# A change to a kernel

A Trainium2 kernel in raw Bass. Each change is traced through the code before it is run; then its result is given, and at the end why.

## The inputs

From the reference program:

~~~python
kernel_name = 'mk_prb_d1_jaxref_r4_8826d1'
_drawn_inputs = setup_inputs
def setup_inputs(seed: int=0):
    np.random.seed(seed)
    _w = jnp.asarray
    def _L0_attn_setup():
        import jax, jax.numpy as jnp
        import numpy as np
        DT_RANK = 64
        D_STATE = 16
        DIM_INNER = 256
        IN_FEATURES = 256
        def _combine(c1, c2):
            a1, b1 = c1
            a2, b2 = c2
            return (a1 * a2, a2 * b1 + b2)
        key = jax.random.key(seed)
        ks = jax.random.split(key, 4)
        B, L = (4, 512)
        x = jax.random.normal(ks[0], (B, L, IN_FEATURES), dtype=jnp.float32)
        W_deltaBC = jax.random.normal(ks[1], (DT_RANK + 2 * D_STATE, IN_FEATURES), dtype=jnp.float32) / np.sqrt(IN_FEATURES)
        W_dt = jax.random.normal(ks[2], (DIM_INNER, DT_RANK), dtype=jnp.float32) / np.sqrt(DT_RANK)
        b_dt = jax.random.normal(ks[3], (DIM_INNER,), dtype=jnp.float32) * 0.01
        A_log = jnp.log(jnp.tile(jnp.arange(1, D_STATE + 1, dtype=jnp.float32), (DIM_INNER, 1)))
        D_param = jnp.ones((DIM_INNER,), dtype=jnp.float32)
        return {'x': x, 'W_deltaBC': W_deltaBC, 'W_dt': W_dt, 'b_dt': b_dt, 'A_log': A_log, 'D_param': D_param}
    _L0_attn_in = _L0_attn_setup()
    def _L0_ffn_setup():
        import jax, jax.numpy as jnp
        import numpy as np
        B, S, H, E, K, F = (4, 512, 256, 8, 128, 1024)
        key = jax.random.key(seed)
        k0, k1, k2, k3 = jax.random.split(key, 4)
        sc = lambda d: 1.0 / np.sqrt(d).astype(np.float32)
        return {'x': jax.random.normal(k0, (B, S, H), jnp.float32), 'Wg': jax.random.normal(k1, (E, H), jnp.float32) * sc(H), 'W1': jax.random.normal(k2, (E, H, F), jnp.float32) * sc(H), 'b1': jnp.zeros((E, F), jnp.float32), 'W2': jax.random.normal(k3, (E, F, H), jnp.float32) * sc(F), 'b2': jnp.zeros((E, H), jnp.float32)}
    _L0_ffn_in = _L0_ffn_setup()
    _d = {'L0_attn_x': _L0_attn_in['x'], 'L0_attn_W_deltaBC': _L0_attn_in['W_deltaBC'], 'L0_attn_W_dt': _L0_attn_in['W_dt'], 'L0_attn_b_dt': _L0_attn_in['b_dt'], 'L0_attn_A_log': _L0_attn_in['A_log'], 'L0_attn_D_param': _L0_attn_in['D_param'], 'L0_ffn_Wg': _L0_ffn_in['Wg'], 'L0_ffn_W1': _L0_ffn_in['W1'], 'L0_ffn_b1': _L0_ffn_in['b1'], 'L0_ffn_W2': _L0_ffn_in['W2'], 'L0_ffn_b2': _L0_ffn_in['b2']}
    _x0 = _d['L0_attn_x']
    _d['L0_attn_x'] = jax.random.normal(jax.random.fold_in(jax.random.key(seed), 1), (32, 512, 256), dtype=_x0.dtype)
    del _x0
    return _d
def setup_inputs(seed=0):
    import zlib
    import numpy as np
    out = dict(_drawn_inputs(seed))
    spreads = {'L0_attn_D_param': (1.0, 0.2), 'L0_ffn_b1': (0.0, 0.8), 'L0_ffn_b2': (0.0, 0.764)}
    factors = {'L0_attn_b_dt': 8.0}
    for name, (base, spread) in spreads.items():
        noise = np.random.default_rng([zlib.crc32(name.encode()), seed]).standard_normal(out[name].shape)
        drawn = base * np.exp(spread * noise) if base else spread * noise
        out[name] = jnp.asarray(drawn.astype(out[name].dtype))
    for name, factor in factors.items():
        out[name] = (out[name] * factor).astype(out[name].dtype)
    return out
~~~

## The kernel

This version passes the check below. Parts that the changes do not touch are left out, as marked.

~~~python
import numpy as np
import concourse.bass as bass
from concourse import mybir
from contextlib import ExitStack
F32 = mybir.dt.float32
BF16 = mybir.dt.bfloat16
F32R = mybir.dt.float32r
U32 = mybir.dt.uint32
I32 = mybir.dt.int32
ALU = mybir.AluOpType
ACT = mybir.ActivationFunctionType
AX = mybir.AxisListType
P = 128
NB, T, D = 32, 512, 256
R, N = 64, 16
# ... lines 16 to 27 stand in the diff
LATE = 6
EPS = 1e-5
GATE = 4
# ... lines 31 to 35 left out
def wait(eng, sem, value):
    if not (isinstance(value, int) and value <= 0):
        eng.wait_ge(sem, value)
def there(index, count):
    return not isinstance(index, int) or 0 <= index < count
def build(nc, x, wdbc, wdt, bdt, alog, dpar, wg, w1, b1, w2, b2, out):
    ctx = ExitStack()
    with ctx:
        def sb(name, shape, dt=F32):
            return ctx.enter_context(nc.sbuf_tensor(name, shape, dt))
        def bank(name):
            return ctx.enter_context(nc.psum_tensor(name, [P, 512], F32))
# ... lines 48 to 54 stand in the diff
        xn_tiles = xn_rows.rearrange("(b p c) d -> b p c d", p=P, c=TC)
        w1_tiles = w1.rearrange("e (c p) f -> e p c f", p=P)
        w2_tiles = w2.rearrange("e (c p) d -> e p c d", p=P)
        ident = sb("ident", [P, P])
        pick = sb("pick", [3 * 2 * N, 2 * N], BF16)
# ... lines 60 to 71 stand in the diff
        w2_sb = sb("w2_sb", [P, 2, FC, D])
        decay = sb("decay", [P, 2, STEPS, HC, T])
        xnt = sb("xnt", [P, 2, HC, T])
# ... lines 75 to 91 stand in the diff
        hid = sb("hid", [P, 2, FC, UT])
        og = sb("og", [P, 2, UB, D])
# ... lines 94 to 98 left out
        xtr = delta[:, :, :, :]
        hflat = hid[:, :, :, :].rearrange("p a f t -> p (a f t)")
        at = [0]
        def small(*shape):
            n = int(np.prod(shape))
            at[0] += n
            t = hflat[:, at[0] - n:at[0]]
            return t.rearrange("p (a b) -> p a b", a=shape[0]) if len(shape) == 2 else t.rearrange(
                "p (a b c) -> p a b c", a=shape[0], b=shape[1])
        probs = small(TC, NB, E)
        stats, mv = small(4, TC, 6), small(4, TC, 2)
# ... lines 110 to 118 stand in the diff
        row_f = sb("row_f", [P, 2])
        b2_f = prod[0:E, 1, 0, 0:D]
        b2_hi, b2_mid, b2_lo = (prod[0:E, 1, 1, i * D // 2:(i + 1) * D // 2].bitcast(BF16) for i in range(3))
        bank_b = bank("bank_b")
        bank_t = bank("bank_t")
        bank_x = ctx.enter_context(nc.psum_tensor("bank_x", [P, 2, HC * T], F32))
# ... lines 125 to 128 left out
        lg_banks = [bank_x[:, 1, 0:T], bank_x[:, 1, T:2 * T]]
        params_in = sem("params_in")
        b1_in = sem("b1_in")
        ident_made = sem("ident_made")
        pick_made = sem("pick_made")
# ... lines 134 to 140 stand in the diff
        b2_moved = sem("b2_moved")
# ... lines 142 to 150 left out
        last_chunk = sem("last_chunk")
# ... lines 152 to 158 stand in the diff
        lexp_done = sem("lexp_done")
# ... lines 160 to 163 left out
        round_op = sem("round_op")
        picks = sem("picks")
        picks_tr = sem("picks_tr")
        picks_done = sem("picks_done")
# ... lines 168 to 182 stand in the diff
        delta_done = sem("delta_done")
        du_done = sem("du_done")
# ... lines 185 to 195 stand in the diff
        y_added = sem("y_added")
# ... lines 197 to 202 left out
        gelu_done = sem("gelu_done")
        down_done = sem("down_done")
        og_done = sem("og_done")
# ... lines 206 to 211 stand in the diff
            return 1 if b == NB - 1 else 3
        def through(emit, count):
# ... lines 214 to 217 left out
        def _(sp):
            def held(sem, value):
                wait(sp, sem, value)
            def load_w1(e, par, free):
                held(up_done, free)
                sp.dma_start(w1_sb[:, par], w1_tiles[e]).then_inc(w1_in[par], 16)
# ... lines 224 to 229 stand in the diff
                    if b == NB:
                        load_w1(0, 0, 0)
                    if there(b, NB):
                        held(xn_done, b - 7)
                        held(last_chunk, b - 7)
                        sp.dma_start(xin[:, r], x_tiles[b]).then_inc(x_in[r], 16)
                    if there(b - 7, NB):
# ... lines 237 to 242 stand in the diff
            through(rows, NB // ROWS)
            held(b2_step, 5)
# ... lines 245 to 250 stand in the diff
                sp.dma_start(xr[:], xn_tiles[b]).then_inc(xr_in, 16)
            load_rows(2)
            def residual(part):
                rows = slice(part * UB, part * UB + UB)
# ... lines 255 to 285 stand in the diff
                for k in range(BU):
                    m, sl = k // SLOTS, k % SLOTS
                    u, b = j * BU + k, j * BODY + m
                    if not there(b, NB):
# ... lines 290 to 301 stand in the diff
                        continue
# ... lines 303 to 317 left out
        def _(pool):
            nc.gpsimd.memset(ident[:], 0.0).then_inc(ident_made, 1)
# ... lines 320 to 325 left out
            for part in range(3):
                pool.wait_ge(pick_made, part + 1)
# ... lines 328 to 336 stand in the diff
                        wait(pool, rows_out[i4], (b - 1) // 4 * 16)
                        wait(pool, xn_tr, b - 4)
                        pool.wait_ge(rstd_done, b)
                        nc.gpsimd.tensor_scalar(xno[:, i4, c], xin[:, (r - 1) % 8, c], rstd[:, i4, c:c + 1], shift[:, i4, c:c + 1],
                                                ALU.mult, ALU.add).then_inc(last_chunk, 1)
# ... lines 342 to 344 left out
                        nc.gpsimd.tensor_tensor(rstd[:, r % 4], vare[:, r % 4], neg_half[:], ALU.pow).then_inc(rstd_done, 1)
# ... lines 346 to 360 stand in the diff
                for i in range(UB):
# ... lines 362 to 365 left out
            def take_delta(nb, par):
                pool.wait_ge(sp_step, nb * 2)
                nc.gpsimd.tensor_tensor(delta[:, par], delta[:, par], zabs[:], ALU.add).then_inc(delta_done, 1)
            def take_du(nb, par, loaded):
# ... lines 370 to 382 stand in the diff
                wait(pool, scattered[w % 2][c], w // 2 * 16)
# ... lines 384 to 398 left out
            def main(j):
                for k in range(BU):
# ... lines 401 to 406 left out
                    for i in range(STEPS):
# ... lines 408 to 430 stand in the diff
                        if i in (1, 2) and there(u - 1, NU) and u < NU:
# ... lines 432 to 440 left out
                            add_y(NB - 1, NU)
# ... lines 442 to 452 stand in the diff
                    g, gq = q * 2 + r // GATE, r // GATE % 2
# ... lines 454 to 459 stand in the diff
                    if there(b - 1, NB):
# ... lines 461 to 468 left out
                    if there(b - 2, NB):
                        par = r % 2
                        act.wait_ge(xn_tr, b - 1)
                        if b in (4, 5):
# ... lines 473 to 499 stand in the diff
                wait(act, du_done, nb - 2)
                wait(act, decay_done, (nb - 2) * 2 * N)
                nc.scalar.activation(zabs[:, dt], bank_t[:], ACT.Abs, bias=bdt_sb[:, dt:dt + 1]).then_inc(z_taken, 1)
                nc.scalar.activation(delta[:, par, dt], bank_t[:], ACT.Relu, bias=bdt_sb[:, dt:dt + 1]).then_inc(z_taken, 1)
            def softplus_exp(nb):
                act.wait_ge(z_taken, nb * 4)
                nc.scalar.activation(zabs[:], zabs[:], ACT.Exp, scale=-1.0).then_inc(sp_step, 1)
            def softplus_ln(nb):
                act.wait_ge(sp_step, nb * 2 - 1)
# ... lines 509 to 517 stand in the diff
                wait(act, scan_done, free)
                for i in steps:
                    n = sl * STEPS + i
                    for dt in range(HC):
                        nc.scalar.activation(decay[:, par, i, dt, 1:T], delta[:, dpar_, dt, 1:T], ACT.Exp,
                                             scale=a_sb[:, dt, n:n + 1]).then_inc(decay_done, 1)
            def gelus(u, k, pair):
                if pair == 0:
                    wait(act, down_done, u - 1)
                act.wait_ge(up_done, u * 4 + pair + 1)
                for f in (2 * pair, 2 * pair + 1):
                    nc.scalar.activation(hid[:, k % 2, f], bank_l[(pair + k) % 2][:, (f % 2) * UT:(f % 2 + 1) * UT],
                                         ACT.Gelu_apprx_tanh, bias=b1_all[:, expert_of(u) * FC + f:expert_of(u) * FC + f + 1]).then_inc(gelu_done, 1)
            def take_xr(b, par, dt):
                act.wait_ge(xr_tr, (b - 2) * HC + dt + 1)
# ... lines 533 to 539 stand in the diff
                wait(act, up_done, used)
                nc.scalar.copy(ext[:, k % 2], bank_t[:].rearrange("p (c t) -> p c t", c=HC)).then_inc(ext_done, 1)
            def scale_og(w):
# ... lines 543 to 545 left out
                for i in range(UB):
                    wait(act, scattered[w % 2][i], w // 2 * 16)
                    nc.scalar.activation(og[:, w % 2, i], bank_l[(w + 1) % 2][:, i * D:(i + 1) * D], ACT.Copy,
                                         scale=gate_all[:, w * UB + i:w * UB + i + 1]).then_inc(og_done, 1)
            act.wait_ge(probs_tr, 2)
            nc.scalar.copy(work[:, 1], bank_l[1][:]).then_inc(work_in, 1)
# ... lines 552 to 559 stand in the diff
# ... lines 560 to 562 left out
            decays(0, 0, 0, 0, 1, range(STEPS))
            act.wait_ge(b1_in, 16)
# ... lines 565 to 570 stand in the diff
# ... lines 571 to 574 left out
                    for pair in range(FC // 2):
                        if there(v, NU):
                            gelus(v, v, pair)
                        if pair == 0 and sl == 2 and there(b, NB) and there(b + 1, NB):
# ... lines 579 to 586 stand in the diff
# ... lines 587 to 591 left out
                    if there(u + 1, NU):
                        nd = ((k + 1) // SLOTS) % 2
                        decays((k + 1) % 2, nd, (sl + 1) % SLOTS, u * 4, b + (2 if sl == 3 else 1),
                               range(STEPS - 1 if sl == 2 else STEPS))
# ... lines 596 to 608 stand in the diff
# ... lines 609 to 613 left out
# ... lines 614 to 620 stand in the diff
# ... lines 621 to 623 left out
            nc.vector.tensor_scalar(row_f[:, 1:2], row_f[:, 0:1], float(HALF * T), None, ALU.add).then_inc(row_made, 1)
# ... lines 625 to 636 left out
            def parameters():
                dve.wait_ge(params_in, 16 * 7)
                nc.vector.tensor_copy(b2_hi, b2_f).then_inc(b2_step, 1)
                dve.wait_ge(b2_step, 1)
                nc.vector.tensor_tensor(b2_f, b2_f, b2_hi, ALU.subtract).then_inc(b2_step, 1)
                dve.wait_ge(b2_step, 2)
                nc.vector.tensor_copy(b2_mid, b2_f).then_inc(b2_step, 1)
                dve.wait_ge(b2_step, 3)
# ... lines 645 to 654 stand in the diff
                    i4 = r % 4
                    g, gp = q * 2 + r // GATE, (r // GATE + 1) % 2
                    gq = 1 - gp
# ... lines 658 to 667 stand in the diff
# ... lines 668 to 697 left out
                    if there(b, NB):
                        dve.wait_ge(mv_done, b * TC + TC)
                        nc.vector.tensor_scalar(vare[:, i4], mv[:, i4, :, 1], EPS, None, ALU.add).then_inc(vare_done, 1)
# ... lines 701 to 706 left out
# ... lines 707 to 713 stand in the diff
                dve.wait_ge(round_op, last[half])
                nc.vector.tensor_scalar(idx_f[:, half], idx_u[:, half], row_f[:, half:half + 1], None,
                                        ALU.add).then_inc(picks, 1)
# ... lines 717 to 741 left out
            def main(j):
                for k in range(BU):
# ... lines 744 to 748 left out
                    for i in range(STEPS):
                        n = sl * STEPS + i
# ... lines 751 to 763 stand in the diff
                                                ALU.mult).then_inc(prod_done, 1)
            through(main, NJ)
        @block.tensor
        def _(pe):
# ... lines 768 to 774 left out
            def rows(q):
                for r in range(ROWS):
# ... lines 777 to 780 left out
                    if there(b, NB):
# ... lines 782 to 784 left out
                        for hc in range(HC):
                            for c in range(TC):
                                i = nc.tensor.transpose(tr_banks[par][:, hc, :].rearrange("p (r c) -> p c r", c=TC)[:, c],
# ... lines 788 to 822 stand in the diff
# ... lines 823 to 828 left out
            def turn_rows(b, dt):
                pe.wait_ge(xr_in, (b - 1) * 16)
                for c in range(TC):
                    o = nc.tensor.transpose(bank_t[:].rearrange("p (r c) -> p c r", c=TC)[:, c], xr[:, c, dt * P:(dt + 1) * P], ident[:])
                o.then_inc(xr_tr, 1)
# ... lines 834 to 850 stand in the diff
            def picks_lines(half):
                pe.wait_ge(picks, half + 1)
                nc.tensor.transpose(picks_bank[half][:, 0:P], idx_f[:, half], ident[:])
# ... lines 854 to 866 stand in the diff
# ... lines 867 to 890 left out
            def main(j):
                for k in range(BU):
# ... lines 893 to 895 left out
                    for q in range(2 * STEPS):
                        s = u * STEPS + q // 2
                        n = sl * STEPS + q // 2
# ... lines 899 to 925 stand in the diff
# ... lines 926 to 951 left out
                        if q == LATE:
# ... lines 953 to 960 stand in the diff
                                if not there(v + 1, NU):
                                    pe.wait_ge(yrow_done, b * 2 - 1)
# ... lines 963 to 969 stand in the diff
# ... lines 970 to 996 left out
~~~

## The check

Each version is built for the chip and then run in the instruction-level simulator with its race detector on. The run must end, and the outputs must be finite and agree with the reference within bounds. A version can fail by a data race, a semaphore race, a deadlock, NaN or inf, wrong values, a read of memory that it has not written, or a refusal by the build. The simulator fills memory that was never written with NaN and refuses most reads of bytes that still belong to an earlier tile.

## Change 1, to the kernel above

~~~diff
--- before.py
+++ after.py
@@ -16,12 +16,16 @@
 E, K, F = 8, 128, 1024
 TC, HC, FC = T // P, D // P, F // P
 BC = R + 2 * N
+PJ = E + BC
+SPLIT = P // N
+NG = NB // SPLIT
 HALF = NB // 2
 UB = 2
 UT = UB * K
 SLOTS = 4
 STEPS = N // SLOTS
 BODY = 4
+GP_STEP = 4
 BU = BODY * SLOTS
 NJ = NB // BODY
 NU = NB * SLOTS
@@ -48,7 +52,8 @@
         def sem(name):
             return ctx.enter_context(nc.semaphore(name))
         xn_rows = nc.dram_tensor("xn_rows", [NB * T, D], F32, kind="Internal").ap()
-        c_rows = nc.dram_tensor("c_rows", [NB, N, T], F32, kind="Internal").ap()
+        bc_rows = nc.dram_tensor("bc_rows", [NB, BC, T], F32, kind="Internal").ap()
+        b_rows = nc.dram_tensor("b_rows", [3, NB * N, T], BF16, kind="Internal").ap()
         x_tiles = x.rearrange("b (p c) d -> b p c d", p=P)
         out_rows = out.rearrange("b t d -> (b t) d")
         out_tiles = out.rearrange("b (p c) d -> b p c d", p=P)
@@ -60,12 +65,11 @@
         ones3 = sb("ones3", [3, P], BF16)
         neg_half = sb("neg_half", [P, TC])
         warm = sb("warm", [P, 1])
-        wdbc_sb = sb("wdbc_sb", [P, HC, BC])
+        wpj_sb = sb("wpj_sb", [P, HC, PJ])
         wdt_sb = sb("wdt_sb", [R, D])
         bdt_sb = sb("bdt_sb", [P, HC])
         a_sb = sb("a_sb", [P, HC, N])
         dpar_sb = sb("dpar_sb", [P, HC])
-        wg_sb = sb("wg_sb", [P, HC, E])
         b1_all = sb("b1_all", [P, E * FC])
         b2_all = sb("b2_all", [3, E * D], BF16)
         w1_sb = sb("w1_sb", [P, 2, HC, F])
@@ -75,17 +79,15 @@
         xr = sb("xr", [P, TC, D])
         delta = sb("delta", [P, 2, HC, T])
         du = sb("du", [P, 2, HC, T])
-        skip = sb("skip", [P, HC, T])
+        skip = sb("skip", [P, 2, HC, T])
         c_all = sb("c_all", [P, 2, STEPS, T])
         prod = sb("prod", [P, 4, HC, T])
         ysum = sb("ysum", [P, 2, HC, T])
         zabs = sb("zabs", [P, HC, T])
+        state = sb("state", [P, HC, T])
         yrow = sb("yrow", [P, 2, TC, D])
-        bc_all = sb("bc_all", [BC, T])
-        bc_hi = sb("bc_hi", [P, T], BF16)
-        bc_mid = sb("bc_mid", [P, T], BF16)
-        bc_lo = sb("bc_lo", [P, T], BF16)
-        bc_rest = sb("bc_rest", [P, T])
+        rank = sb("rank", [R, T])
+        b_parts = sb("b_parts", [P, 3, 2, T], BF16)
         bcs = sb("bcs", [3 * 2 * N, 2, T], BF16)
         ex = sb("ex", [P, 2, UB, D])
         ext = sb("ext", [P, 2, HC, UT])
@@ -110,9 +112,9 @@
         lsh, lexp = small(2, TC * GATE, E), small(2, TC * GATE, E)
         vare, rstd, shift = (small(4, TC) for _ in range(3))
         lmax, lsum, lrec = (small(2, TC * GATE) for _ in range(3))
-        wg_wide = small(HC * GATE, GATE * E)
-        lgt = small(1, T)[0:GATE * E, 0]
         work = prod[:, 0, :, :]
+        proj = prod[0:PJ, 2:4, :, :].rearrange("p a b t -> p (a b) t")
+        b_whole = ysum[:, :, :, :].rearrange("p a b t -> p (a b) t")
         vals, idx_f = small(2, K), small(2, K)
         idx_u = small(2, K).bitcast(U32)
         row_i = sb("row_i", [P, 2], I32)
@@ -134,7 +136,7 @@
         row_made = sem("row_made")
         consts_set = sem("consts_set")
         zero_set = sem("zero_set")
-        wide_set = sem("wide_set")
+        stack_set = sem("stack_set")
         a_exp = sem("a_exp")
         a_made = sem("a_made")
         b2_step = sem("b2_step")
@@ -152,7 +154,8 @@
         xn_tr = sem("xn_tr")
         xnt_done = sem("xnt_done")
         logits_done = sem("logits_done")
-        lgt_done = sem("lgt_done")
+        proj_done = sem("proj_done")
+        proj_out = [sem(f"proj_out{i}") for i in range(4)]
         lg_tr = sem("lg_tr")
         lmax_done = sem("lmax_done")
         lsh_done = sem("lsh_done")
@@ -168,15 +171,13 @@
         xnt_in = [sem(f"xnt_in{i}") for i in range(2)]
         xr_in = sem("xr_in")
         xr_tr = sem("xr_tr")
-        bc_proj = sem("bc_proj")
         hi_done = sem("hi_done")
-        all_done = sem("all_done")
         rest_done = sem("rest_done")
         mid_done = sem("mid_done")
         lo_done = sem("lo_done")
-        hi_moved = sem("hi_moved")
-        lo_moved = sem("lo_moved")
-        mid_moved = sem("mid_moved")
+        parts_out = [sem(f"parts_out{i}") for i in range(2)]
+        rank_in = sem("rank_in")
+        b_in = [sem(f"b_in{i}") for i in range(2)]
         z_done = sem("z_done")
         z_taken = sem("z_taken")
         sp_step = sem("sp_step")
@@ -185,11 +186,11 @@
         skip_done = sem("skip_done")
         decay_done = sem("decay_done")
         b_ready = sem("b_ready")
-        c_out = sem("c_out")
         c_in = [sem(f"c_in{i}") for i in range(2)]
         bx_done = sem("bx_done")
         scan_done = sem("scan_done")
         prod_done = sem("prod_done")
+        gp_prod_done = sem("gp_prod_done")
         sum_done = sem("sum_done")
         y_tr = sem("y_tr")
         yrow_done = sem("yrow_done")
@@ -206,6 +207,12 @@
         scattered = [[sem(f"scattered{p}{i}") for i in range(UB)] for p in range(2)]
         def batch_of(u, i):
             return u // 64 * HALF + u % 8 * UB + i
+        def sums(s):
+            return s - (s + N - 1) // N
+        def gp_prods(s):
+            return (s + N - 1 - GP_STEP) // N
+        def dve_prods(s):
+            return s - gp_prods(s)
         def expert_of(u):
             return u // 8 % E
         def y_slot(b):
@@ -224,6 +231,26 @@
             def load_w2(e, par, free):
                 held(down_done, free)
                 sp.dma_start(w2_sb[:, par], w2_tiles[e]).then_inc(w2_in[par], 16)
+            def store_proj(b):
+                held(proj_done, b + 1)
+                sp.dma_start(bc_rows[b], proj[E:PJ, b % 4]).then_inc(proj_out[b % 4], 16)
+                sp.dma_start(b_whole[b % SPLIT * N:b % SPLIT * N + N, b // SPLIT],
+                             proj[E + R:E + R + N, b % 4]).then_inc(proj_out[b % 4], 16)
+            def store_parts(g):
+                for part, done in enumerate((hi_done, mid_done, lo_done)):
+                    held(done, g + 1)
+                    sp.dma_start(b_rows[part, g * P:(g + 1) * P, :], b_parts[:, part, g % 2]).then_inc(parts_out[g % 2], 16)
+            def load_b(nb, par, used):
+                g = (nb - 1) // SPLIT
+                held(parts_out[g % 2], (g // 2 + 1) * 48)
+                held(b_ready, used)
+                held(stack_set, 1)
+                for part in range(3):
+                    sp.dma_start(bcs[2 * N * part:2 * N * part + N, par],
+                                 b_rows[part, nb * N - N:nb * N, :]).then_inc(b_in[par], 16)
+            def load_rank(nb):
+                held(z_done, nb * 2 - 2)
+                sp.dma_start(rank[:], bc_rows[nb - 1, 0:R, :]).then_inc(rank_in, 16)
             def rows(q):
                 for r in range(ROWS):
                     b = q * ROWS + r
@@ -237,6 +264,10 @@
                         held(xn_done, b - 6)
                         held(last_chunk, b - 6)
                         sp.dma_start(xn_tiles[b - 7], xno[:, (b - 7) % 4]).then_inc(rows_out[(b - 7) % 4], 16)
+                    if there(b - 9, NB):
+                        store_proj(b - 9)
+                    if b in (3 * SPLIT + 3, 4 * SPLIT + 3):
+                        store_parts(b // SPLIT - 3)
                     if b in (8, 9):
                         held(xnt_done, b * 2 - 14)
                         sp.dma_start(xnt[:, b - 8], xtr[:, b - 8]).then_inc(xnt_in[b - 8], 16)
@@ -245,6 +276,11 @@
             for row, part in enumerate((b2_hi, b2_mid, b2_lo)):
                 sp.dma_start(b2_all[row:row + 1, :].rearrange("p (e d) -> p e d", e=E), part).then_inc(b2_moved, 16)
             load_w2(0, 0, 0)
+            store_proj(NB - 1)
+            for r in range(4):
+                held(proj_out[r], 32 * NB // 4)
+            load_rank(1)
+            load_b(1, 0, 0)
             def load_rows(b):
                 held(rows_out[b % 4], (b // 4 + 1) * 16)
                 held(xr_tr, (b - 2) * HC)
@@ -255,31 +291,18 @@
                 sp.dma_start(out[rows], x[rows]).then_inc(resid_out[part * UB // HALF], 16)
             for part in range(4):
                 residual(part)
-            def move_high(nb, par, used):
-                held(all_done, nb)
-                sp.dma_start(c_rows[nb - 1], bc_all[BC - N:BC, :]).then_inc(c_out, 16)
-                held(hi_done, nb)
-                held(b_ready, used)
-                sp.dma_start(bcs[0:32, par], bc_hi[64:96, :]).then_inc(hi_moved, 16)
-            def move_mid(nb, par):
-                held(mid_done, nb)
-                sp.dma_start(bcs[32:64, par], bc_mid[64:96, :]).then_inc(mid_moved, 16)
-            def move_low(nb, par):
-                held(lo_done, nb)
-                sp.dma_start(bcs[64:96, par], bc_lo[64:96, :]).then_inc(lo_moved, 16)
             def load_c(u):
-                held(c_out, (u // SLOTS + 1) * 16)
-                held(prod_done, (u - 1) * STEPS)
+                held(prod_done, dve_prods((u - 1) * STEPS))
+                held(gp_prod_done, gp_prods((u - 1) * STEPS))
                 first = u % SLOTS * STEPS
-                sp.dma_start(c_all[:, u % 2], c_rows[u // SLOTS:u // SLOTS + 1, first:first + STEPS, :]
+                sp.dma_start(c_all[:, u % 2], bc_rows[u // SLOTS:u // SLOTS + 1, R + N + first:R + N + first + STEPS, :]
                              .broadcast_to([P, STEPS, T])).then_inc(c_in[u % 2], 16)
-            move_high(1, 0, 0)
-            move_mid(1, 0)
-            move_low(1, 0)
             for r in range(4):
                 held(rows_out[r], 16 * NB // 4)
             held(xn_tr, NB)
             load_c(0)
+            for g in range(2, NG):
+                store_parts(g)
             for part in range(4, HALF // UB):
                 residual(part)
             def main(j):
@@ -290,12 +313,10 @@
                         continue
                     if there(u + 1, NU):
                         load_c(u + 1)
+                    if sl == 0 and there(b + 1, NB):
+                        load_rank(b + 2)
                     if sl == 1 and there(b + 1, NB):
-                        move_high(b + 2, (m + 1) % 2, b * N)
-                    if sl == 2 and there(b + 1, NB):
-                        move_mid(b + 2, (m + 1) % 2)
-                    if sl == 3 and there(b + 1, NB):
-                        move_low(b + 2, (m + 1) % 2)
+                        load_b(b + 2, (m + 1) % 2, b * N)
                     if sl == 2 and there(b + 3, NB):
                         load_rows(b + 3)
                     if sl != 0:
@@ -328,9 +349,20 @@
                 nc.gpsimd.affine_select(out=pick[:], in_=pick[:], compare_op=ALU.not_equal, fill=1.0,
                                         base=-32 * part, pattern=[[-1, 2 * N]],
                                         channel_multiplier=1).then_inc(pick_made, 1)
+            def split_rest(g):
+                pool.wait_ge(hi_done, g + 1)
+                nc.gpsimd.tensor_tensor(b_whole[:, g], b_whole[:, g], b_parts[:, 0, g % 2], ALU.subtract).then_inc(rest_done, 1)
+            def split_lo(g):
+                pool.wait_ge(mid_done, g + 1)
+                wait(pool, parts_out[g % 2], g // 2 * 48)
+                nc.gpsimd.tensor_tensor(b_parts[:, 2, g % 2], b_whole[:, g], b_parts[:, 1, g % 2], ALU.subtract).then_inc(lo_done, 1)
             def rows(q):
                 for r in range(ROWS):
                     b = q * ROWS + r
+                    if b in (2 * SPLIT + 1, 3 * SPLIT + 1, 4 * SPLIT + 1):
+                        split_rest(b // SPLIT - 2)
+                    if b in (2 * SPLIT + 3, 3 * SPLIT + 3, 4 * SPLIT + 3):
+                        split_lo(b // SPLIT - 2)
                     if there(b - 1, NB):
                         i4, c = (r - 1) % 4, TC - 1
                         pool.wait_ge(shift_done, b)
@@ -346,15 +378,6 @@
             through(rows, NB // ROWS)
             for r in range(4):
                 pool.wait_ge(rows_out[r], 16 * NB // 4)
-            def take_rest(nb):
-                pool.wait_ge(all_done, nb)
-                pool.wait_ge(hi_done, nb)
-                wait(pool, lo_done, nb - 1)
-                nc.gpsimd.tensor_tensor(bc_rest[0:BC, :], bc_all[:], bc_hi[0:BC, :], ALU.subtract).then_inc(rest_done, 1)
-            def take_lo(nb):
-                pool.wait_ge(mid_done, nb)
-                wait(pool, lo_moved, nb * 16 - 16)
-                nc.gpsimd.tensor_tensor(bc_lo[0:BC, :], bc_rest[0:BC, :], bc_mid[0:BC, :], ALU.subtract).then_inc(lo_done, 1)
             def gather(u):
                 wait(pool, ex_tr, u - 1)
                 pool.wait_ge(picks_done, 2 + u // 64 * 2)
@@ -370,13 +393,13 @@
                 pool.wait_ge(delta_done, nb)
                 pool.wait_ge(xnt_in[par], loaded)
                 nc.gpsimd.tensor_tensor(du[:, par], delta[:, par], xnt[:, par], ALU.mult).then_inc(du_done, 1)
-            take_rest(1)
-            take_lo(1)
             for v in range(2):
                 gather(v)
             take_delta(1, 0)
             take_du(1, 0, 16)
             gather(2)
+            split_rest(NG - 1)
+            split_lo(NG - 1)
             y_before = {}
             def scatter(w, c):
                 pool.wait_ge(og_done, w * UB + UB)
@@ -408,23 +431,27 @@
                         n = sl * STEPS + i
                         s = b * N + n
                         if there(b, NB):
-                            pool.wait_ge(prod_done, s + 1)
-                            if n == 0:
-                                pool.wait_ge(skip_done, b + 1)
+                            if n == GP_STEP:
+                                pool.wait_ge(scan_done, s + 1)
+                                pool.wait_ge(c_in[u % 2], (u // 2 + 1) * 16)
+                                wait(pool, sum_done, sums(s - 2))
+                                nc.gpsimd.tensor_tensor(prod[:, i], state[:], c_all[:, u % 2, i][:, None, :].broadcast_to([P, HC, T]),
+                                                        ALU.mult).then_inc(gp_prod_done, 1)
+                                pool.wait_ge(gp_prod_done, b + 1)
+                            else:
+                                pool.wait_ge(prod_done, dve_prods(s + 1))
+                            if n == 1:
                                 wait(pool, y_tr, b * 2 - 2)
-                                first = skip[:]
+                                first = prod[:, i - 1]
                             else:
-                                pool.wait_ge(sum_done, s)
+                                wait(pool, sum_done, sums(s))
                                 first = ysum[:, m % 2]
-                            nc.gpsimd.tensor_tensor(ysum[:, m % 2], first, prod[:, i], ALU.add).then_inc(sum_done, 1)
+                            if n > 0:
+                                nc.gpsimd.tensor_tensor(ysum[:, m % 2], first, prod[:, i], ALU.add).then_inc(sum_done, 1)
                         if sl == 3 and i == 0 and there(b, NB) and there(b + 1, NB):
                             take_delta(b + 2, (m + 1) % 2)
                             wait(pool, bx_done, b * N)
                             take_du(b + 2, (m + 1) % 2, (j * 2 + (m + 1) // 2 + 1) * 16)
-                        if sl == 1 and i == 0 and there(b, NB) and there(b + 1, NB):
-                            take_rest(b + 2)
-                        if sl == 2 and i == 1 and there(b, NB) and there(b + 1, NB):
-                            take_lo(b + 2)
                         if i == 0:
                             if there(u + 3, NU):
                                 gather(u + 3)
@@ -442,11 +469,20 @@
             through(main, NJ)
         @block.scalar
         def _(act):
-            for dst, src in ((wg_sb[:], wg.rearrange("(c p) e -> p c e", p=P)), (a_sb[:], alog), (b2_f, b2),
-                             (wdbc_sb[:], wdbc.rearrange("(c p) m -> p c m", p=P)), (wdt_sb[:], wdt),
+            for dst, src in ((wpj_sb[:, :, 0:E], wg.rearrange("(c p) e -> p c e", p=P)), (a_sb[:], alog), (b2_f, b2),
+                             (wpj_sb[:, :, E:PJ], wdbc.rearrange("(c p) m -> p c m", p=P)), (wdt_sb[:], wdt),
                              (bdt_sb[:], bdt), (dpar_sb[:], dpar)):
                 act.dma_start(dst, src).then_inc(params_in, 16)
             act.dma_start(b1_all[:], b1).then_inc(b1_in, 16)
+            def split_hi(g):
+                for r in range(4):
+                    act.wait_ge(proj_out[r], (g + 1) * SPLIT // 4 * 32)
+                wait(act, parts_out[g % 2], g // 2 * 48)
+                nc.scalar.copy(b_parts[:, 0, g % 2], b_whole[:, g]).then_inc(hi_done, 1)
+            def split_mid(g):
+                act.wait_ge(rest_done, g + 1)
+                wait(act, parts_out[g % 2], g // 2 * 48)
+                nc.scalar.copy(b_parts[:, 1, g % 2], b_whole[:, g]).then_inc(mid_done, 1)
             def rows(q):
                 for r in range(ROWS):
                     b = q * ROWS + r
@@ -454,6 +490,10 @@
                     if b == 5:
                         act.wait_ge(params_in, 16 * 7)
                         nc.scalar.activation(a_sb[:], a_sb[:], ACT.Exp).then_inc(a_exp, 1)
+                    if b in (2 * SPLIT, 3 * SPLIT, 4 * SPLIT):
+                        split_hi(b // SPLIT - 2)
+                    if b in (2 * SPLIT + 2, 3 * SPLIT + 2, 4 * SPLIT + 2):
+                        split_mid(b // SPLIT - 2)
                     if b == TURN0 + 2:
                         act.wait_ge(probs_tr, 1)
                         nc.scalar.copy(work[:, 0], bank_b[:]).then_inc(work_in, 1)
@@ -473,27 +513,19 @@
                             act.wait_ge(xnt_in[par], 16)
                         wait(act, logits_done, b - 3)
                         nc.scalar.copy(xtr[:, par], tr_banks[par]).then_inc(xnt_done, 2)
+                    if there(b - 3, NB):
+                        act.wait_ge(logits_done, b - 2)
+                        wait(act, proj_out[(r - 3) % 4], (b - 3) // 4 * 32)
+                        wait(act, lg_tr, (b - 3) // GATE)
+                        nc.scalar.copy(proj[:, (r - 3) % 4], lg_banks[(r - 3) % 2][0:PJ, :]).then_inc(proj_done, 1)
                     if r % GATE == 1 and there(g - 2, NB // GATE):
                         act.wait_ge(lsh_done, g - 1)
                         nc.scalar.activation(lexp[:, gq], lsh[:, gq], ACT.Exp).then_inc(lexp_done, 1)
             through(rows, NB // ROWS)
-            def take_bc(nb):
-                act.wait_ge(bc_proj, nb)
-                wait(act, rest_done, nb - 1)
-                wait(act, z_done, nb * 2 - 2)
-                wait(act, c_out, nb * 16 - 16)
-                nc.scalar.copy(bc_all[:], bank_t[0:BC, :]).then_inc(all_done, 1)
-                wait(act, hi_moved, nb * 16 - 16)
-                nc.scalar.copy(bc_hi[0:BC, :], bank_t[0:BC, :]).then_inc(hi_done, 1)
             def take_yrow(half, y):
                 act.wait_ge(y_tr, y * 2 + half + 1)
                 wait(act, y_added, (y - 1) * 16)
                 nc.scalar.copy(yrow[:, y % 2, 2 * half:2 * half + 2], bank_t[:].rearrange("p (c d) -> p c d", c=2)).then_inc(yrow_done, 1)
-            def take_mid(nb):
-                act.wait_ge(rest_done, nb)
-                wait(act, mid_moved, nb * 16 - 16)
-                wait(act, lo_done, nb - 1)
-                nc.scalar.copy(bc_mid[0:BC, :], bc_rest[0:BC, :]).then_inc(mid_done, 1)
             def take_z(nb, par, dt):
                 act.wait_ge(z_done, nb * 2 - 1 + dt)
                 wait(act, delta_done, nb - 1)
@@ -509,9 +541,9 @@
                 nc.scalar.activation(zabs[:], zabs[:], ACT.Ln, bias=1.0).then_inc(sp_step, 1)
             def skip_term(par, loaded, used):
                 act.wait_ge(xnt_in[par], loaded)
-                wait(act, sum_done, used)
+                wait(act, y_tr, used)
                 for dt in range(HC):
-                    i = nc.scalar.activation(skip[:, dt], xnt[:, par, dt], ACT.Copy, scale=dpar_sb[:, dt:dt + 1])
+                    i = nc.scalar.activation(skip[:, par, dt], xnt[:, par, dt], ACT.Copy, scale=dpar_sb[:, dt:dt + 1])
                 i.then_inc(skip_done, 1)
             def decays(par, dpar_, sl, free, nb, steps):
                 act.wait_ge(delta_done, nb)
@@ -533,7 +565,6 @@
                 if dt == 0:
                     act.wait_ge(du_done, b - 1)
                     act.wait_ge(skip_done, b - 1)
-                    act.wait_ge(bc_proj, b - 1)
                 nc.scalar.copy(xnt[:, par, dt], bank_t[:]).then_inc(xnt_in[par], 16 // HC)
             def take_ext(k, nu, used):
                 act.wait_ge(ex_tr, nu)
@@ -552,8 +583,6 @@
             act.wait_ge(a_made, 1)
             act.wait_ge(logits_done, NB)
             skip_term(0, 16, 0)
-            take_bc(1)
-            take_mid(1)
             for dt in range(HC):
                 take_z(1, 0, dt)
             softplus_exp(1)
@@ -565,6 +594,8 @@
             for pair in range(FC // 2):
                 gelus(0, 0, pair)
             take_ext(1, 2, 0)
+            split_hi(NG - 1)
+            split_mid(NG - 1)
             def main(j):
                 for k in range(BU):
                     m, sl = k // SLOTS, k % SLOTS
@@ -579,8 +610,6 @@
                             take_z(b + 2, (m + 1) % 2, 1)
                         if pair == 0 and 0 < b < NB and sl == y_slot(b):
                             take_yrow(0, b - 1)
-                        if pair == 1 and sl == 3 and there(b, NB) and there(b + 1, NB):
-                            skip_term((m + 1) % 2, (j * 2 + (m + 1) // 2 + 1) * 16, b * N + 1)
                         if pair == 0 and sl < HC and there(b, NB) and there(b + 2, NB):
                             take_xr(b + 2, m % 2, sl)
                         if pair == 2 and there(v + 1, NU):
@@ -596,13 +625,12 @@
                     if there(b, NB) and there(b + 1, NB):
                         if sl == 2:
                             softplus_ln(b + 2)
-                        if sl == 0:
-                            take_bc(b + 2)
                         if sl == 1:
-                            take_mid(b + 2)
                             take_z(b + 2, (m + 1) % 2, 0)
                     if 0 < b < NB and sl == y_slot(b):
                         take_yrow(1, b - 1)
+                    if sl == 3 and there(b, NB) and there(b + 1, NB):
+                        skip_term((m + 1) % 2, (j * 2 + (m + 1) // 2 + 1) * 16, b * 2)
                     if v == NU:
                         scale_og(NU - 1)
                     if u == NU:
@@ -614,7 +642,7 @@
         @block.vector
         def _(dve):
             nc.vector.memset(ones3[:], 1.0).then_inc(consts_set, 1)
-            nc.vector.memset(wg_wide, 0.0).then_inc(wide_set, 1)
+            nc.vector.memset(bcs[:], 0.0).then_inc(stack_set, 1)
             dve.wait_ge(row_made, 1)
             nc.vector.tensor_scalar(row_i[:, 1:2], row_i[:, 0:1], P - E, (T // E).bit_length() - 1, ALU.bitwise_and,
                                     ALU.logical_shift_left).then_inc(row_made, 1)
@@ -645,10 +673,6 @@
                 nc.vector.tensor_tensor(b2_f, b2_f, b2_mid, ALU.subtract).then_inc(b2_step, 1)
                 dve.wait_ge(b2_step, 4)
                 nc.vector.tensor_copy(b2_lo, b2_f).then_inc(b2_step, 1)
-                for hc in range(HC):
-                    for place in range(GATE):
-                        dve.wait_ge(wide_set, 1)
-                        nc.vector.tensor_copy(wg_wide[:, hc * GATE + place, place * E:(place + 1) * E], wg_sb[:, hc]).then_inc(wide_set, 1)
             def rows(q):
                 for r in range(ROWS):
                     b = q * ROWS + r
@@ -658,10 +682,6 @@
                     first = r % GATE == 1 and there(g - 2, NB // GATE)
                     second = r % GATE == 3 and there(g - 2, NB // GATE)
                     lg = bank_t[:, 0:TC * GATE * E].rearrange("p (a e) -> p a e", e=E)
-                    if r % GATE == 3 and there(g - 1, NB // GATE):
-                        dve.wait_ge(logits_done, g * GATE)
-                        wait(dve, lg_tr, g - 1)
-                        nc.vector.tensor_copy(lgt, lg_banks[gp][0:GATE * E, :]).then_inc(lgt_done, 1)
                     if first:
                         dve.wait_ge(lg_tr, g - 1)
                         nc.vector.reduce_max(lmax[:, gq], lg, axis=AX.X).then_inc(lmax_done, 1)
@@ -707,7 +727,10 @@
             def multiply_b(s, par, b):
                 dve.wait_ge(b_ready, s + 1)
                 dve.wait_ge(du_done, b + 1)
-                wait(dve, prod_done, s - 1)
+                if (s - 2) % N == GP_STEP:
+                    wait(dve, scan_done, s - 1)
+                else:
+                    wait(dve, prod_done, dve_prods(s - 1))
                 nc.vector.tensor_tensor(bank_x[:, s % 2].rearrange("p (c t) -> p c t", c=HC), du[:, par],
                                         bank_b[:][:, None, :].broadcast_to([P, HC, T]), ALU.mult).then_inc(bx_done, 1)
             def picks_numbered(half):
@@ -751,13 +774,20 @@
                         s = b * N + n
                         dve.wait_ge(decay_done, s * 2 + 2)
                         dve.wait_ge(bx_done, s + 1)
-                        nc.vector.tensor_tensor_scan(bank_x[:, s % 2], decay[:, k % 2, i].rearrange("p c t -> p (c t)"),
+                        if n == GP_STEP:
+                            wait(dve, gp_prod_done, b)
+                            into = state[:].rearrange("p c t -> p (c t)")
+                        else:
+                            into = bank_x[:, s % 2]
+                        nc.vector.tensor_tensor_scan(into, decay[:, k % 2, i].rearrange("p c t -> p (c t)"),
                                                      bank_x[:, s % 2], 0.0, ALU.mult, ALU.add).then_inc(scan_done, 1)
                         if there(s + 1, NB * N):
                             multiply_b(s + 1, par if n < N - 1 else 1 - par, b if n < N - 1 else b + 1)
                         if i == 0:
                             dve.wait_ge(c_in[u % 2], (u // 2 + 1) * 16)
-                        wait(dve, sum_done, s - 3)
+                        if n == GP_STEP:
+                            continue
+                        wait(dve, sum_done, sums(s - 2 if (s - 4) % N == 0 else s - 3))
                         dve.wait_ge(scan_done, s + 1)
                         nc.vector.tensor_tensor(prod[:, i], bank_x[:, s % 2].rearrange("p (c t) -> p c t", c=HC),
                                                 c_all[:, u % 2, i][:, None, :].broadcast_to([P, HC, T]),
@@ -788,35 +818,28 @@
                                                         xno[:, r % 4, c, hc * P:(hc + 1) * P], ident[:])
                         i.then_inc(xn_tr, 1)
                     if there(b - 1, NB):
-                        pp, place = (r - 1) % 2, (r - 1) % GATE
-                        lg = lg_banks[(r - 1) // GATE % 2]
+                        pp = (r - 1) % 2
                         pe.wait_ge(xnt_done, b * 2)
-                        if place == 0:
-                            wait(pe, lgt_done, q * 2 + (r - 1) // GATE - 1)
+                        wait(pe, proj_done, b - 2)
                         if b == 1:
-                            pe.wait_ge(wide_set, 1 + HC * GATE)
+                            pe.wait_ge(params_in, 16 * 7)
                         for hc in range(HC):
-                            i = nc.tensor.matmul(lg[0:GATE * E, :], wg_wide[:, hc * GATE + place], xtr[:, pp, hc],
-                                                 start=(place == 0 and hc == 0), stop=(place == GATE - 1 and hc == HC - 1))
+                            i = nc.tensor.matmul(lg_banks[pp][0:PJ, :], wpj_sb[:, hc], xtr[:, pp, hc],
+                                                 start=(hc == 0), stop=(hc == HC - 1))
                         i.then_inc(logits_done, 1)
                     g = q * 2 + r // GATE
                     if r % GATE == 1 and there(g - 1, NB // GATE):
-                        pe.wait_ge(lgt_done, g)
+                        pe.wait_ge(proj_done, g * GATE)
                         wait(pe, lsh_done, g - 1)
                         for c in range(TC):
-                            i = nc.tensor.transpose(bank_t[:, c * GATE * E:(c + 1) * GATE * E], lgt[:, c * P:(c + 1) * P],
-                                                    ident[0:GATE * E, 0:GATE * E])
+                            for place in range(GATE):
+                                i = nc.tensor.transpose(bank_t[:, (c * GATE + place) * E:(c * GATE + place + 1) * E],
+                                                        proj[0:E, place, c * P:(c + 1) * P], ident[0:E, 0:E])
                         i.then_inc(lg_tr, 1)
             through(rows, NB // ROWS)
-            def project(nb, par, loaded):
-                pe.wait_ge(xnt_in[par], loaded)
-                for hc in range(HC):
-                    i = nc.tensor.matmul(bank_t[0:BC, :], wdbc_sb[:, hc], xnt[:, par, hc],
-                                         start=(hc == 0), stop=(hc == HC - 1))
-                i.then_inc(bc_proj, 1)
             def expand(nb, dt):
-                pe.wait_ge(all_done, nb)
-                nc.tensor.matmul(bank_t[:], wdt_sb[:, dt * P:(dt + 1) * P], bc_all[0:R, :],
+                pe.wait_ge(rank_in, nb * 16)
+                nc.tensor.matmul(bank_t[:], wdt_sb[:, dt * P:(dt + 1) * P], rank[:],
                                  start=True, stop=True).then_inc(z_done, 1)
             def chosen_columns(k, count, taken):
                 pe.wait_ge(gathered[k % 2], count)
@@ -834,17 +857,17 @@
             def y_rows(par, half):
                 for c in (2 * half, 2 * half + 1):
                     for dt in range(HC):
-                        o = nc.tensor.transpose(bank_t[:, (c % 2) * D + dt * P:(c % 2) * D + (dt + 1) * P],
-                                                ysum[:, par, dt, :].rearrange("p (r c) -> p c r", c=TC)[:, c], ident[:])
+                        part = bank_t[:, (c % 2) * D + dt * P:(c % 2) * D + (dt + 1) * P]
+                        for term in (ysum, skip):
+                            o = nc.tensor.matmul(part, term[:, par, dt, :].rearrange("p (r c) -> p c r", c=TC)[:, c], ident[:],
+                                                 start=(term is ysum), stop=(term is skip), is_transpose=True)
                 o.then_inc(y_tr, 1)
             def spread_b(s, n, par):
                 wait(pe, bx_done, s)
                 nc.tensor.matmul(bank_b[:], pick[:, n:n + 1].broadcast_to([3 * 2 * N, P]), bcs[:, par],
                                  start=True, stop=True).then_inc(b_ready, 1)
-            def stack_whole(b):
-                pe.wait_ge(hi_moved, b * 16 + 16)
-                pe.wait_ge(mid_moved, b * 16 + 16)
-                pe.wait_ge(lo_moved, b * 16 + 16)
+            def stack_whole(par, count):
+                pe.wait_ge(b_in[par], count)
             pe.wait_ge(pick_made, 4)
             pe.wait_ge(consts_set, 2)
             pe.wait_ge(b2_moved, 16 * 3)
@@ -854,13 +877,11 @@
                 nc.tensor.transpose(picks_bank[half][:, P:2 * P], vals[:, half], ident[:]).then_inc(picks_tr, 1)
             probs_lines(1, bank_l[1], NB // GATE)
             picks_lines(0)
-            project(1, 0, 16)
-            pe.wait_ge(hi_done, 1)
             expand(1, 0)
             pe.wait_ge(z_taken, 2)
             expand(1, 1)
             pe.wait_ge(work_in, 2)
-            stack_whole(0)
+            stack_whole(0, 48)
             spread_b(0, 0, 0)
             pe.wait_ge(z_taken, 4)
             chosen_columns(0, 32, 0)
@@ -899,27 +920,22 @@
                         if there(b, NB):
                             if q % 2 == 0 and there(s + 1, NB * N):
                                 if n == N - 1:
-                                    stack_whole(b + 1)
+                                    stack_whole((m + 1) % 2, (j * 2 + (m + 1) // 2 + 1) * 48)
                                 spread_b(s + 1, (n + 1) % N, m % 2 if n < N - 1 else (m + 1) % 2)
                         if q == 0 and sl == 2 and there(b, NB) and there(b + 1, NB):
                             pe.wait_ge(z_taken, b * 4 + 6)
                             expand(b + 2, 1)
                         if q == 0 and 0 < b < NB and sl == y_slot(b):
-                            pe.wait_ge(sum_done, b * N)
+                            pe.wait_ge(sum_done, sums(b * N))
+                            pe.wait_ge(skip_done, b)
                             y_rows((m - 1) % 2, 0)
                         if q == 1 and sl < HC and there(b, NB) and there(b + 2, NB):
                             if sl == 0:
                                 wait(pe, yrow_done, b * 2 - 2)
-                            if sl == 1:
-                                pe.wait_ge(all_done, b + 2)
-                                pe.wait_ge(hi_done, b + 2)
                             turn_rows(b + 2, sl)
                         if q == 3 and there(v + 1, NU):
                             if sl < HC and there(b, NB) and there(b + 2, NB):
                                 pe.wait_ge(xnt_in[m % 2], (b // 2 + 1) * 16 + (sl + 1) * 16 // HC)
-                            if sl == 1 and there(b + 1, NB):
-                                pe.wait_ge(all_done, b + 2)
-                                pe.wait_ge(hi_done, b + 2)
                             if sl == 2 and there(b + 1, NB):
                                 pe.wait_ge(z_taken, b * 4 + 8)
                             if sl == y_slot(b) and there(b - 1, NB):
@@ -953,8 +969,6 @@
                             if there(v + 1, NU):
                                 pe.wait_ge(ext_done, v + 2)
                             if there(u, NU) and there(b + 1, NB):
-                                if sl == 0:
-                                    project(b + 2, (m + 1) % 2, (j * 2 + (m + 1) // 2 + 1) * 16)
                                 if sl == 1:
                                     expand(b + 2, 0)
                             if 0 < b < NB and sl == y_slot(b):
@@ -963,7 +977,8 @@
                                 y_rows((m - 1) % 2, 1)
                         if q in (5, 6) and u == NU:
                             pe.wait_ge(yrow_done, NB * 2 - 7 + q)
-                            pe.wait_ge(sum_done, NB * N)
+                            pe.wait_ge(sum_done, sums(NB * N))
+                            pe.wait_ge(skip_done, NB)
                             y_rows((NB - 1) % 2, q - 5)
             through(main, NJ)
 _NAMES = ["x", "wdbc", "wdt", "bdt", "alog", "dpar", "wg", "w1", "b1", "w2", "b2"]
~~~

### Trace

1. Hunks in order.
- Constants: `PJ`=104, `SPLIT`=8, `NG`=4, `GP_STEP`=4.
- DRAM: `c_rows` gives way to `bc_rows` and `b_rows`.
- SBUF: `wpj_sb` merges two weights. `skip` doubles. `state`, `rank`, `b_parts` are added, and `bc_*` go.
- Views: `proj` over `prod[0:104, 2:4]`, and `b_whole` over `ysum`.
- Semaphores: `stack_set`, `proj_done`, `proj_out`, `parts_out`, `rank_in`, `b_in`, `gp_prod_done`.
- Counters: `sums`, `gp_prods`, `dve_prods`.
- SP: `store_proj`, `store_parts`, `load_b`, `load_rank`; `load_c` reads `bc_rows`.
- Pool: `split_rest`, `split_lo`, one product per batch, and no sum at n=0.
- Scalar: `split_hi`, `split_mid`, a projection copy; `skip_term` moves.
- Vector: a `bcs` memset, the step-4 scan into `state`; the `lgt` copies go.
- PE: 104-row projection, 8-row transposes, `y_rows` summing two transposes, `project` gone.

2. Space, in bytes per partition. Constants and small weights up to `b2_all` come to 7204. `w1_sb`+`w2_sb` 32768 gives 39972. `decay` 32768 gives 72740. `xnt`, `xr`, `delta`, `du`, `skip` (8192+4096+8192+8192+8192) give 109604. `c_all`, `prod` give 142372. `ysum`, `zabs`, `state`, `yrow` (8192+4096+4096+8192) give 166948. `rank`, `b_parts`, `bcs` (2048+6144+2048) give 177188. `ex`, `ext`, `hid`, `og` (4096+4096+16384+4096) give 205860. `row_i`/`row_f` add 16. The Trainium skill's SBUF page gives about 208 KiB usable, 212992. About 7 KiB remains for lines 94 to 98, which are left out. `gate_all` needs 256 columns, 1024 bytes, and an index table of that size another 1024. That would fit, but the total is not fully formed.

3. Projection ring. PE at row b projects batch b-1 into `lg_banks[(r-1)%2]` after `wait(pe, proj_done, b - 2)`, so batch b-3 has left that bank. Scalar at row b copies batch b-3 from `lg_banks[(r - 3) % 2]` after `logits_done` b-2. Trip b=3: batch 0, `logits_done` 1, slot 0. Trip b=7: batch 4, slot 0, needs `proj_out[0]`≥32 and `lg_tr`≥1. Both DMAs of batch 0 make 32, and group 0's transposes make `lg_tr` 1. At most one batch per slot is in flight, so a full multiple of 32 is unambiguous, even under the Trainium skill's DMA warning on shared semaphores. Weights: `pe.wait_ge(params_in, 16 * 7)` at b=1 closes them.

4. Does that ring deadlock? Scalar row 7 needs `store_proj(0)`, at SP row 9, which needs only `proj_done` 1, from scalar row 3. SP row 9 also carries the `xnt[:, 1]` copy that scalar row 5 awaits; again row 3 suffices. PE row 4g+1 waits `proj_done` 4g, copied at scalar row 4g+2, whose inputs are `logits_done` 4g and `xn_tr` 4g+1, both from PE row 4g. No cycle. Transposes land at column `(c*4+place)*8`, the same order that the 32-row transpose gave.

5. Row extent. The body of `through` is left out. `store_proj(b - 9)` and the separate `store_proj(NB - 1)` match rows 0 to 39: batch 30 at 39, batch 31 afterwards. `b in (16,24,32)` needs integer rows; the passing `b in (4, 5)` and `b == NB` are Python tests of the same type.

6. B splitting. Group 0: scalar row 16 waits each `proj_out[r]`≥64, so batches 0 to 7. The last is stored at SP row 16, which needs nothing beyond scalar row 15. Pool row 17 subtracts hi, scalar row 18 copies mid, Pool row 19 makes lo after `mid_done`. SP row 27 stores group 0. Group 2 at row 32 reuses slot 0 after `parts_out[0]`≥48. Group 3 waits all `proj_out`≥256, held by the last store. SP reaches `store_parts(3)` after loading batch 0's `rank` and B, so PE, scalar and Pool can reach `split_lo(3)`. Closed.

7. `b_whole` against `ysum`. Pool's first `ysum` write is at n=1 of batch 0. Pool itself issued `split_lo(3)` earlier, after `mid_done` 4, so scalar's reads are over. `proj` against `prod[:, 2]`: Vector's products follow `b_ready`, which follows `b_in`, which SP issued after holding all `proj_out`. `lg_tr` was awaited by Vector. Closed.

8. `bcs` and `rank`. Rows 32·part+0..15 come from `b_rows`; the other 16 are zero from the memset, and `held(stack_set, 1)` precedes the DMA. Batch 1: par 1, count 48. Batch 2 (m=1): par 0, 96. Batch 4 (m=3): par 0, (0+2+1)·48=144. All match. Overwrite: batch b+1 waits `b_ready` b·16, the end of batch b-1. `load_rank(b+2)` waits `z_done` 2b+2, both expansions of the previous use. B group 1 at b=7 waits `parts_out[1]`≥48; group 2 waits `parts_out[0]`≥96.

9. Counters. `sums(s)` drops each n=0: sums(1)=0, sums(2)=1, sums(16)=15, sums(17)=15. `gp_prods(4)`=0, `gp_prods(5)`=1, `gp_prods(20)`=1, `gp_prods(21)`=2. `dve_prods(5)`=4. These agree with one Vector product per step except n=4.

10. Step 4 of batch b. Vector scans into `state` after `gp_prod_done` b. Pool waits `scan_done` s+1 and `c_in`, then overwrites `prod[:, 0]` after `sums(s-2)`, which includes the n=1 sum that read it. It waits `gp_prod_done` b+1 before adding. At n=8 Vector rewrites `prod[:, 0]` after `sums(s-3)`, which includes the step-4 sum. `continue` skips only the product and the two waits before it, on `sum_done` and `scan_done`. The bank of step 4 is rewritten for step 6 after `scan_done`, by the branch `(s - 2) % N == GP_STEP`. `load_c` waits both product counters. No GpSimd operand is in PSUM.

11. `skip` lifetime. Batch b+1's term is written at slot 3 of batch b after `y_tr` 2b, so batch b-1's rows are out. Scalar has already done `take_yrow(1, b-1)`, so no cycle. `y_rows(b-1)` waits `skip_done` b. Batch 31's term is made at b=30 and read with par 1 under `skip_done` 32. The later `xnt` overwrite waits `skip_done` b+1.

12. Do two transposes accumulate? Each 128-column part starts with `ysum` and follows with `skip`, start false. The Trainium skill's PSUM page excludes only 1- and 2-byte transposes from adding, and says that an fp32 transpose sets the bit. Each pair ends before the next start clears the bank's bits, so finished parts keep their data.

13. Removed waits on `bank_t`. With `project` gone, the slot-1 `turn_rows` follows `ext_done` from the slot-0 LATE point. `expand(b+2,0)` follows slot 1's `ext_done`; `z_taken` 4b+6 guards dt=1, and 4b+8 guards the next columns. In the prologue, `picks_lines(0)` waits on Vector's picks, after its last logits read. Closed.

14. No fault remains. The riskiest new access is the double transpose into `bank_t`, closed by `start=(term is ysum)` on fp32 data, followed by `ysum` doubling as `b_whole`, closed against scalar's reads by Pool's `mid_done` wait. Residual risk lies in the unseen allocations and in hidden counts. The forecast is a pass.

Verdict before the run: it passes the check (chance of passing: 82 in 100).

### Result

The version failed with a data race.

~~~text
RaceCondition: Single-core race (core 0)
WRITE(hid) without proper synchronization with prior op READ(hid) which is DVE instruction #432, but this WRITE is only synchronized with DVE instructions through #429.
Prior Instruction I-12175 : DVE MatchReplace out=[dt.float32@prod_set+512:[[4096, 128], [1, 512]]] in=[dt.float32@hid_set+1952:[[4096, 128], [1, 8]], dt.float32@prod_set+512:[[4096, 128], [1, 512]]] imm_value=-1.0  update:S[round_op]++1
Current Instruction I-6300 : ACT Activation out=[dt.float32@hid_set+1792:[[4096, 128], [1, 256]]] in=[dt.float32@bank_l_set+768:[[1024, 128], [1, 256]], dt.float32@b1_all_set+7:[[64, 128], [1, 1]], 1, 0] func=ActivationFunctionType.Gelu_apprx_tanh  update:S[gelu_done]++1
~~~

## Trying a fix

The message sets Vector's `MatchReplace`, reading eight columns of `hid` from 1952 with `work[:, 1]`, against the `gelus` write of columns 1792 to 2047 (k even, f=7). That write is ordered after Vector only through #429; the read is #432. `small` hands out 1024+128+512+48+96=1808 columns before `vals`. Deleting `wg_wide` (256) and `lgt` (512) moved `vals` from 2576 down to 1808, so its second half starts at 1936 and 1952 is its third group of eight. Unit 0's gelus now overwrite picks still being made. `idx_f` and `idx_u` also moved, into 2064 to 2575, part of which unit 1's first pair writes. A repair must restore all three places. Reserving the 768 columns does so without delaying gelus; moving only `vals` would leave the index tables early.

~~~diff
--- before.py
+++ after.py
@@ -113,4 +113,5 @@
         vare, rstd, shift = (small(4, TC) for _ in range(3))
         lmax, lsum, lrec = (small(2, TC * GATE) for _ in range(3))
+        at[0] += HC * GATE * GATE * E + T
         work = prod[:, 0, :, :]
         proj = prod[0:PJ, 2:4, :, :].rearrange("p a b t -> p (a b) t")
~~~

`vals` returns to 2576 to 2831 and the index tables end at 3344, inside the 4096 columns of `hid`, so no SBUF is added. Unit 0's gelus end at column 2047, and unit 1's first reach `vals` in pair 1, as in the passing version. The ordering of that later write is likely unchanged, though it rests on left-out lines. The run stopped early, so a fault in the step-4 product or the double transpose could still show. Chance of passing: 80 in 100.

The patched version passed the check.

The pass confirms that moving the scratch up ends the reported race; that later `gelus` writes are ordered by a chain in left-out lines stays a guess, and the version was not run on a chip. The patch cures the fault, adds no order and leaves 768 columns of `hid` unused as scratch. "A repair must restore all three places" is too strong: for the blamed write, a start of `vals` at 2048 or above suffices.

## Why change 1 failed

The rule is that an alias of `hid` needs either columns outside the next writer's, or an order after its last reader. Before the change, Vector's search had the first: unit 0 writes only the half below 2048. The second is missing: `gelus(0, 0, pair)` waits on `up_done`, and the message shows the write ordered after Vector only through #429, before the read #432. The Trainium skill's overview says that engines run independently and that unsynchronized access is a real hazard, so a chip could match against overwritten maxima and choose wrong rows; not run.

The trace in hindsight. No step visited the bump allocator. Step 1 recorded only that "the `lgt` copies go" and omitted the removal of `wg_wide` and `lgt` from the `small` sequence. Step 2 counted `hid` as 16384 bytes, which is right, but a total says nothing about offsets inside it. It was assumed that deleting scratch tensors frees space and moves nothing live.

Adding the printed shapes up to `vals` and comparing the sum with `FC * UT` shows the straddle at once. The prologue line `gelus(0, 0, pair)` and its printed waits then raise the question of who still uses `vals[:, 1]`.

Step 14's "No fault remains" is false. Its "riskiest new access" missed the moved aliases. The run of the patched version showed no second fault.

To carry over. When a change removes, adds, resizes or reorders an allocation in a bump allocator that aliases a live buffer, recompute the offset of every later allocation and check which half of that buffer each one now meets, and what orders that half's first new writer after the scratch's last reader.
